# A change to a kernel

A Trainium2 kernel in raw Bass. Each change is traced through the code before it is run; then its result is given, and at the end why.

## The inputs

From the reference program:

~~~python
kernel_name = 'mk_dlrm_tower_d1_rec_r8_a25f33'
~~~

The reference program's inputs, by name, type and shape:

~~~text
dense_ctx: float32 [512, 16]
ids: int32 [512, 32]
tbl_0: float32 [125000, 64]
tbl_1: float32 [125000, 64]
tbl_2: float32 [125000, 64]
tbl_3: float32 [1250, 64]
tbl_4: float32 [1000, 64]
tbl_5: float32 [12500, 64]
tbl_6: float32 [12500, 64]
tbl_7: float32 [12500, 64]
tbl_8: float32 [1250, 64]
tbl_9: float32 [1250, 64]
tbl_10: float32 [1000, 64]
tbl_11: float32 [1250, 64]
tbl_12: float32 [1250, 64]
tbl_13: float32 [1000, 64]
tbl_14: float32 [1250, 64]
tbl_15: float32 [1250, 64]
tbl_16: float32 [1000, 64]
tbl_17: float32 [1250, 64]
tbl_18: float32 [1250, 64]
tbl_19: float32 [1000, 64]
tbl_20: float32 [1250, 64]
tbl_21: float32 [1250, 64]
tbl_22: float32 [1250, 64]
tbl_23: float32 [1250, 64]
tbl_24: float32 [1250, 64]
tbl_25: float32 [12500, 64]
tbl_26: float32 [1250, 64]
tbl_27: float32 [12500, 64]
tbl_28: float32 [12500, 64]
tbl_29: float32 [1250, 64]
tbl_30: float32 [12500, 64]
tbl_31: float32 [1250, 64]
W_top1: float32 [272, 512]
b_top1: float32 [512]
W_top2: float32 [512, 256]
b_top2: float32 [256]
W_top3: float32 [256, 1]
L0_rec_W0: float32 [128, 1024]
L0_rec_b0: float32 [128]
L0_rec_W1: float32 [128, 4096]
L0_rec_b1: float32 [128]
~~~

## The kernel

This version passes the check below.

~~~python
import concourse.bass as bass
from concourse import mybir
from contextlib import ExitStack
import numpy as np
B = 512
M = 32
D = 64
O = 128
HALF = M // 2
SHIFTS = 4
LAST = 4
QUART = HALF // 2
GRAM = QUART
OUTER, INNER, SQUARE, NEXT = 0, 16, 24, 32
NEAR = QUART * (QUART + 1) // 2
FAR = HALF
PAIRS = NEAR + 2 * FAR
COLS = PAIRS + GRAM + 1
VCOLS = NEAR + 1 + FAR
WIDE_Z = HALF + QUART
NEAR_X, FAR_X = QUART * WIDE_Z, QUART * HALF
UNIT = 32
SUB = UNIT // 2
GROUP = 8
UNITS = 4
CHUNK = UNIT * UNITS
CHUNKS = B // CHUNK
ALL = CHUNKS * UNITS
PER_GATHER = 128 // M
TILES = UNIT // PER_GATHER
NARROW = 2
BLOCKS = [(u, 2) for u in range(0, ALL - 2, 2)] + [(ALL - 2, 1), (ALL - 1, 1)]
TOP1, TOP2 = 512, 256
DENSE = 16
BANK = 512
W1_PARTS = (0, 2, 8, 16, 24, 32)
def build(nc, table, ids, base, w1t, w0p, w0x, w0g, cin_b, top1, top1d, top2, top3, b_top, dense, out):
    F32, I32 = mybir.dt.float32, mybir.dt.int32
    ALU, ACT = mybir.AluOpType, mybir.ActivationFunctionType
    with ExitStack() as ctx:
        def sb(name, cols, dt=F32):
            return ctx.enter_context(nc.sbuf_tensor(name, [128, cols], dt))
        def sem(name):
            return ctx.enter_context(nc.semaphore(name))
        def at(t, col, dims, part=0, parts=128):
            row = t[:, :].ap[0][0]
            return bass.AP(t[:, :].tensor, part * row + col, [[row, parts]] + dims)
        t_sb = sb("t_sb", 2 * COLS * CHUNK)
        coef = sb("coef", M * (NEAR_X + FAR_X))
        coef_t_at = COLS * CHUNK
        rows = sb("rows", UNITS * TILES * D)
        prod = [sb(f"prod{n}", SUB // 2 * 4 * COLS) for n in range(4)]
        xx = [sb(f"xx{n}", SUB * M) for n in range(2)]
        w1_sb = sb("w1_sb", M * O)
        w0g_sb = sb("w0g_sb", GRAM * O)
        ident = sb("ident", 128)
        stack = [sb(f"stack{n}", UNIT * n) for n in (1, 2)]
        acc_sb = [sb(f"acc_sb{n}", 2 * O) for n in range(2)]
        hid1 = [sb(f"hid1_{n}", TOP1) for n in range(2)]
        hid2 = [sb(f"hid2_{n}", TOP2) for n in range(2)]
        y_sb = sb("y_sb", B)
        cin_bias = sb("cin_bias", 4)
        top_bias = sb("top_bias", 6)
        top3_sb = sb("top3_sb", 2)
        idx = sb("idx", ALL * TILES, I32)
        cross = coef
        far_at = M * NEAR_X
        near_in, far_in = 0, 2 * 4 * (NEAR + 1)
        cross_in = far_in + 2 * 2 * 4 * FAR
        base_in = cross_in + 2 * 4 * QUART * WIDE_Z
        ids_in = base_in + idx.shape[1]
        w0p_at = coef_t_at + 128 * VCOLS
        w0x_at = w0p_at + 2 * 4 * VCOLS
        top1_at, top1d_at = 0, 2 * TOP1
        top2_at = top1d_at + TOP1
        dense_at = top2_at + 4 * TOP2
        z_at = dense_at + B
        psum = ctx.enter_context(nc.psum_tensor("psum", [128, 8 * BANK], F32))
        def bank(n, col=0, cols=BANK, part=0, parts=128):
            return psum[part:part + parts, n * BANK + col:n * BANK + col + cols]
        XT = (0, 6)
        ACC = 1
        TG = 2
        TOP = 7
        Z_BANK = [TOP] * 6 + [XT[0]] * 3
        C_BANKS = (TOP, ACC, TG, TG + 1)
        W_BANKS = (TG, TG + 1, TG + 2, TG + 3, ACC, TOP)
        ids_in_sb = sem("ids_in_sb")
        w0p_in_sb, w0x_in_sb = sem("w0p_in_sb"), sem("w0x_in_sb")
        w1_in_sb = [sem(f"w1_in_sb{n}") for n in range(len(W1_PARTS) - 1)]
        small_in_sb = sem("small_in_sb")
        top_in_sb = sem("top_in_sb")
        w0g_in_sb = sem("w0g_in_sb")
        idx_ready = sem("idx_ready")
        ident_zero, ident_ready = sem("ident_zero"), sem("ident_ready")
        gathered = [[sem(f"gathered{s}_{g}") for g in range(2)] for s in range(UNITS)]
        xt_done = sem("xt_done")
        xx_ready = sem("xx_ready")
        gram_ready = sem("gram_ready")
        prod_ready = sem("prod_ready")
        fills_ready = sem("fills_ready")
        w0_ready = sem("w0_ready")
        bias_ready = sem("bias_ready")
        t_done = sem("t_done")
        t_copied = [sem(f"t_copied{p}") for p in range(2)]
        packed = [sem(f"packed{b}") for b in range(len(BLOCKS))]
        block_done = sem("block_done")
        acc_copied = sem("acc_copied")
        z_done, z_copied = sem("z_done"), sem("z_copied")
        stack_ready = sem("stack_ready")
        u_done = sem("u_done")
        u_copied = sem("u_copied")
        fold_step = sem("fold_step")
        coef_tr = sem("coef_tr")
        coef_ready = [sem(f"coef_ready{n}") for n in range(2)]
        l1_done, l1_ready = sem("l1_done"), sem("l1_ready")
        l2_done, l2_ready = sem("l2_done"), sem("l2_ready")
        l3_done, l3_ready = sem("l3_done"), sem("l3_ready")
        stored = sem("stored")
        SLOTS = [(n, 2) for n in range(0, M, 2)]
        STEPS_W = (("near", 0), ("near", 1), ("far", 0), ("far", 1), ("near", 2), ("near", 3))
        for kind, n in STEPS_W:
            SLOTS += [(QUART * n + x, 2) for x in range(0, QUART, 2)] if kind == "near" else [(HALF * n + x, 4) for x in range(0, HALF, 4)]
        FIRST = M // 2
        V_GROUPS = -(-VCOLS // 4)
        COPIER = [n % 2 for n in range(V_GROUPS)]
        FOLD_ALL = 12
        TOP_DMAS = 6
        def wait(eng, s, n):
            if n > 0:
                eng.wait_ge(s, n)
        block = ctx.enter_context(nc.Block())
        def t_at(u):
            return u // UNITS % 2 * COLS * CHUNK + u % UNITS * UNIT
        BOTH, FIRST_GROUP, SECOND_GROUP = (0, 2), (0, 1), (1, 1)
        LAST_HALF = 2 * ALL - 1
        def copier(half, n):
            if half < 2 * NARROW or half == LAST_HALF - 1:
                return [(0, BOTH), (1, BOTH)] if n == 0 else []
            if half == LAST_HALF:
                return [(n, BOTH)]
            return [(1, FIRST_GROUP), (0, BOTH)] if n == 0 else [(1, SECOND_GROUP)]
        def copied(n, groups):
            halves = sum(copier(h, n) != [] for h in range(2 * NARROW, groups // 2))
            return (min(groups, 4 * NARROW) if n == 0 else 0) + halves
        def transpose_rows(pe, u, g):
            pe.wait_ge(gathered[u % UNITS][g], 16 * TILES // 2 * (u // UNITS + 1))
            for ready in (xx_ready, prod_ready):
                wait(pe, ready, 2 * (u - 1) + g + 1)
            for t in range(TILES // 4):
                c = (u % UNITS * TILES + TILES // 2 * g + 2 * t) * D
                last = pe.matmul(bank(XT[g], 128 * t, 128), rows[:, c:c + 2 * D], ident[:, :],
                                 is_transpose=True, start=True, stop=True)
            last.then_inc(xt_done, 1)
        def narrow_group(pe, u, v):
            g = v // 2
            p, x0 = prod[2 * (u % 2) + g], g * SUB // 2 * M
            for n in range(GROUP // 2):
                j = GROUP // 2 * (v % 2) + n
                x = x0 + j * M
                for k in range(2):
                    for e in range(2):
                        y = (4 * j + 2 * k + e) * COLS
                        for r in range(2):
                            last = pe.matmul(bank(TG + 2 * (v % 2) + r, n * COLS, COLS, 32 * (2 * e + k), M),
                                             xx[u % 2][D * r:D * (r + 1), x:x + M],
                                             p[D * r:D * (r + 1), y:y + COLS], start=True, stop=True)
            return last
        def wide_group(pe, u, v):
            g = v // 2
            p, x0 = prod[2 * (u % 2) + g], g * SUB // 2 * M
            for n in range(2):
                for i in range(2):
                    j = 4 * (v % 2) + 2 * i + n
                    x, y = x0 + j * M, 4 * j * COLS
                    for k in range(2):
                        for r in range(2):
                            last = pe.matmul(bank(TG + 2 * (v % 2) + r, 2 * n * COLS, 2 * COLS, 32 * (2 * i + k), M),
                                             xx[u % 2][D * r:D * (r + 1), x:x + M],
                                             p[D * r:D * (r + 1), y + 2 * k * COLS:y + 2 * (k + 1) * COLS],
                                             start=True, stop=True)
            return last
        def t_group(pe, u, v):
            if v % 2 == 0:
                pe.wait_ge(gram_ready, 2 * u + v // 2 + 1)
                pe.wait_ge(prod_ready, 2 * u + v // 2 + 1)
            for n in range(2 if u < NARROW or v % 2 == 0 else 0):
                wait(pe, t_copied[n], copied(n, 4 * u + v - (1 if u < NARROW else 0)))
            last = (narrow_group if u < NARROW else wide_group)(pe, u, v)
            last.then_inc(t_done, 1)
        def t_half(pe, u, g):
            t_group(pe, u, 2 * g)
            t_group(pe, u, 2 * g + 1)
        def narrow_copy(act, u, v):
            act.wait_ge(t_done, 4 * u + v + 1)
            src = at(psum, (TG + 2 * (v % 2)) * BANK, [[1, COLS], [BANK, 2], [COLS, GROUP // 2]])
            dst = at(t_sb, t_at(u) + v * GROUP // 2, [[CHUNK, COLS], [SUB, 2], [1, GROUP // 2]])
            act.activation(dst, src, ACT.Copy).then_inc(t_copied[0], 1)
        def wide_copy(eng, copy, n, u, g):
            mine = copier(2 * u + g, n)
            if not mine:
                return
            if u == UNITS and g == 0:
                eng.wait_ge(coef_tr, V_GROUPS)
            if u >= 2 * UNITS:
                eng.wait_ge(block_done, (u - 2 * UNITS) // 2 + 1)
            for p, (t, groups) in mine:
                eng.wait_ge(t_done, 4 * u + 2 * g + t + groups)
                for e in range(2):
                    src = at(psum, (TG + 2 * t) * BANK + e * COLS, [[1, COLS], [BANK, 2 * groups], [2 * COLS, 2]], D * p, D)
                    dst = at(t_sb, t_at(u) + g * SUB + GROUP * p + 4 * t, [[CHUNK, COLS], [2, 2 * groups], [1, 2]], D * e, D)
                    last = copy(dst, src)
            last.then_inc(t_copied[n], 1)
        def act_copy_t(act, u, g):
            if u < NARROW:
                narrow_copy(act, u, 2 * g)
                narrow_copy(act, u, 2 * g + 1)
            else:
                wide_copy(act, lambda o, i: act.activation(o, i, ACT.Copy), 0, u, g)
        def dve_copy_t(dve, u, g):
            wide_copy(dve, dve.tensor_copy, 1, u, g)
        def act_xx(act, u, g):
            act.wait_ge(xt_done, 2 * u + g + 1)
            wait(act, t_done, 4 * (u - 2) + 2 * (g + 1))
            x0 = g * SUB // 2 * M
            act.activation(xx[u % 2][:, x0:x0 + SUB // 2 * M], bank(XT[g], 0, SUB // 2 * M), ACT.Copy).then_inc(xx_ready, 1)
        def act_gram(act, u, g):
            act.wait_ge(xx_ready, 2 * u + g + 1)
            wait(act, t_done, 4 * (u - 2) + 2 * (g + 1))
            src = at(xx[u % 2], g * SUB // 2 * M, [[GRAM, 2 * SUB], [1, GRAM]])
            dst = at(prod[2 * (u % 2) + g], PAIRS, [[COLS, 2 * SUB], [1, GRAM]])
            act.activation(dst, src, ACT.Copy).then_inc(gram_ready, 1)
        def products(dve, u, g):
            p, x, x0 = prod[2 * (u % 2) + g], xx[u % 2], g * SUB // 2 * M
            dve.wait_ge(xt_done, 2 * u + g + 1)
            dve.wait_ge(xx_ready, 2 * u + g + 1)
            wait(dve, t_done, 4 * (u - 2) + 2 * (g + 1))
            def pairs(col, out, first, a, second, b):
                return dve.tensor_tensor(at(p, col, out), at(psum, XT[g] * BANK + a, first), at(x, x0 + b, second), ALU.mult)
            pairs(OUTER, [[COLS, 2 * SUB], [4, 4], [1, 4]], [[QUART, 2 * SUB], [1, 4], [0, 4]], 0,
                  [[QUART, 2 * SUB], [0, 4], [1, 4]], 4)
            pairs(INNER, [[COLS, 2 * SUB], [4, 2], [2, 2], [1, 2]], [[QUART, 2 * SUB], [4, 2], [1, 2], [0, 2]], 0,
                  [[QUART, 2 * SUB], [4, 2], [0, 2], [1, 2]], 2)
            pairs(SQUARE, [[COLS, 2 * SUB], [1, QUART]], [[QUART, 2 * SUB], [1, QUART]], 0,
                  [[QUART, 2 * SUB], [1, QUART]], 0)
            pairs(NEXT, [[COLS, 2 * SUB], [1, 4]], [[QUART, 2 * SUB], [2, 4]], 0, [[QUART, 2 * SUB], [2, 4]], 1)
            pairs(NEAR, [[COLS, 2 * SUB], [1, 2 * FAR]], [[HALF, SUB], [1, QUART], [0, QUART]], 0,
                  [[HALF, SUB], [0, QUART], [1, QUART]], QUART).then_inc(prod_ready, 1)
        Z_HALF, Z_QUART = (QUART, 0, 0, 0), (0, HALF, HALF, HALF)
        def w_bank(n):
            return W_BANKS[n % len(W_BANKS)]
        def w_bank_free(pe, n):
            wait(pe, u_copied, n - len(W_BANKS) + 1)
        def pair_products(pe, n):
            x0, count = SLOTS[n]
            w_bank_free(pe, n)
            if n == 0:
                pe.wait_ge(w0_ready, 1)
            for x in range(x0, x0 + count):
                if x in W1_PARTS:
                    pe.wait_ge(w1_in_sb[W1_PARTS.index(x)], 16)
                last = pe.matmul(bank(w_bank(n), (x - x0) * 4 * VCOLS, 4 * VCOLS), w1_sb[:, x * O:(x + 1) * O],
                                 at(t_sb, w0p_at + x // HALF * 4 * VCOLS, [[1, 4 * VCOLS]]), start=True, stop=True)
            last.then_inc(u_done, 1)
        def near_products(pe, n):
            x0, count = SLOTS[n]
            w_bank_free(pe, n)
            if n == FIRST:
                pe.wait_ge(w0_ready, 2)
            for x in range(x0, x0 + count):
                last = pe.matmul(bank(w_bank(n), (x - x0) * NEAR_X, NEAR_X), w1_sb[:, x * O:(x + 1) * O],
                                 at(t_sb, w0x_at + x // QUART * NEAR_X, [[1, NEAR_X]]), start=True, stop=True)
            last.then_inc(u_done, 1)
        def far_products(pe, n):
            x0, count = SLOTS[n]
            w_bank_free(pe, n)
            q = x0 // QUART ^ 1
            for x in range(x0, x0 + count):
                last = pe.matmul(bank(w_bank(n), (x - x0) * FAR_X, FAR_X), w1_sb[:, x * O:(x + 1) * O],
                                 at(t_sb, w0x_at + q * NEAR_X + Z_HALF[q], [[WIDE_Z, QUART], [1, HALF]]), start=True, stop=True)
            last.then_inc(u_done, 1)
        def copy_pairs(act, n):
            act.wait_ge(u_done, n + 1)
            src = at(psum, w_bank(n) * BANK, [[4 * VCOLS, 2], [VCOLS, 4], [1, VCOLS]])
            dst = at(t_sb, coef_t_at + SLOTS[n][0], [[1, 2], [M, 4], [128, VCOLS]])
            act.activation(dst, src, ACT.Copy).then_inc(u_copied, 1)
        def copy_cross(act, n):
            x0, count = SLOTS[n]
            c, size = (x0 * NEAR_X, 2 * NEAR_X) if count == 2 else (far_at + x0 * FAR_X, 4 * FAR_X)
            act.wait_ge(u_done, n + 1)
            act.activation(cross[:, c:c + size], bank(w_bank(n), 0, size), ACT.Copy).then_inc(u_copied, 1)
        def add_cross(dve, col, block, field, dims, src, src_dims):
            dst = coef_t_at + col * 128 + M * block + field
            return dve.tensor_tensor(at(t_sb, dst, dims), at(t_sb, dst, dims), at(cross, src, src_dims), ALU.add)
        def near_parts(q):
            k, e = divmod(q, 2)
            if q in (0, 3):
                return [(0, QUART if q == 0 else 0, WIDE_Z)]
            return [(Z_HALF[q], HALF * (1 - k), HALF), (Z_QUART[q], HALF * k + QUART * (1 - e), QUART)]
        def fold_near(dve, q, second):
            YS, XS, block, x = WIDE_Z, NEAR_X, 2 * (q % 2) + q // 2, q * QUART
            for z, f, n in near_parts(q):
                def add(col, dims, x_n, y_n, strides):
                    return add_cross(dve, col, block, f, [[128 * d, c] for d, c in dims] + [[1, n]],
                                     (x + x_n) * XS + y_n * YS + z, [[d, c] for d, (_, c) in zip(strides, dims)] + [[1, n]])
                add(OUTER, [(4, 4), (1, 4)], *((4, 0, (YS, XS)) if second else (0, 4, (XS, YS))))
                for m in (0, 4):
                    add(INNER + m, [(2, 2), (1, 2)], *((m + 2, m, (YS, XS)) if second else (m, m + 2, (XS, YS))))
                last = add(NEXT, [(1, 4)], *((1, 0) if second else (0, 1)), (2 * XS + 2 * YS,))
                if not second:
                    last = add(SQUARE, [(1, QUART)], 0, 0, (XS + YS,))
            last.then_inc(fold_step, 1)
        def fold_far(dve, k, second):
            def add(col, blocks, dims, x, a, src_dims):
                block = [[M * (blocks[1] - blocks[0]), len(blocks)]]
                return add_cross(dve, NEAR + 1 + col, blocks[0], HALF * (1 - k), block + dims + [[1, HALF]],
                                 far_at + (HALF * k + x) * FAR_X + a * HALF, src_dims + [[1, HALF]])
            for half in range(1 if k == 0 else 2):
                blocks, step = ((0, 1, 2, 3), 2) if k == 0 else ((1 - half, 3 - half), 4)
                if second:
                    for n in range(2):
                        last = add(n * QUART, blocks, [[128, QUART]], QUART, 2 * half + n, [[step * HALF, len(blocks)], [FAR_X, QUART]])
                else:
                    last = add(0, blocks, [[128, FAR]], 2 * half, 0, [[step * FAR_X, len(blocks)], [HALF, FAR]])
            last.then_inc(fold_step, 1)
        def copied_w(dve, step):
            dve.wait_ge(u_copied, FIRST + 4 * (step + 1))
        def transpose_coef(pe, n):
            if n == 0:
                pe.wait_ge(fold_step, FOLD_ALL)
            if n >= 4:
                pe.wait_ge(coef_ready[COPIER[n - 4]], COPIER[:n - 3].count(COPIER[n - 4]))
            for i in range(4 * n, min(4 * n + 4, VCOLS)):
                c = coef_t_at + i * 128
                last = pe.matmul(bank(C_BANKS[n % 4], (i - 4 * n) * 128, 128), t_sb[:, c:c + 128],
                                 ident[:, :], is_transpose=True, start=True, stop=True)
            last.then_inc(coef_tr, 1)
        def copy_coef(eng, copy, n):
            c = min(4, VCOLS - 4 * n) * O
            eng.wait_ge(coef_tr, n + 1)
            copy(coef[:, 4 * n * O:4 * n * O + c], bank(C_BANKS[n % 4], 0, c)).then_inc(coef_ready[COPIER[n]], 1)
        PARTS = (0, 13, 25, NEAR + 1, VCOLS)
        T_COL = [*range(NEAR), COLS - 1, *range(NEAR, NEAR + FAR)]
        def pack(sp, b):
            u, units = BLOCKS[b]
            for n in range(2):
                wait(sp, t_copied[n], copied(n, 4 * (u + units)))
            for e in range(2):
                for k in range(2):
                    dims = [[CHUNK, FAR], [1, units * UNIT]]
                    c, p = t_at(u) + NEAR * CHUNK, 2 * M * e + HALF * (1 - k)
                    sp.dma_start(at(t_sb, c, dims, p + M * (1 - k), HALF),
                                 at(t_sb, c + FAR * CHUNK, dims, p + M * k, HALF)).then_inc(packed[b], 16)
        def contract(pe, b, part):
            u, units = BLOCKS[b]
            if part == 0:
                for n in range(2):
                    wait(pe, t_copied[n], copied(n, 4 * (u + units)))
                wait(pe, acc_copied, b)
                for i in range(GRAM):
                    contract_tile(pe, b, i, GRAM, 0, PAIRS + i, w0g_sb[:, i * O:(i + 1) * O])
            if part == 3:
                pe.wait_ge(packed[b], 4 * 16)
            for i in range(PARTS[part], PARTS[part + 1]):
                last = contract_tile(pe, b, i, VCOLS, 1, T_COL[i], coef[:, i * O:(i + 1) * O])
            if part == 3:
                last.then_inc(block_done, 1)
        def contract_tile(pe, b, i, n, half, col, w):
            u, units = BLOCKS[b]
            width = units * UNIT
            places = 128 // width
            c, j = t_at(u) + col * CHUNK, i % places * width
            return pe.matmul(bank(ACC, half * O, O, j, width), t_sb[:, c:c + width], w,
                             start=i < places, stop=i >= n - places, tile_position=(0, j))
        def copy_acc(eng, copy, b):
            eng.wait_ge(block_done, b + 1)
            wait(eng, z_done, b - 1)
            copy(acc_sb[b % 2][:, :], bank(ACC, 0, 2 * O)).then_inc(acc_copied, 1)
        def z_out(b, n):
            width = BLOCKS[b][1] * UNIT
            return bank(Z_BANK[b], 2 * O + n * width, width)
        def sum_z(pe, b):
            if b == 0:
                pe.wait_ge(stack_ready, 2)
            pe.wait_ge(acc_copied, b + 1)
            if Z_BANK[b] == TOP:
                wait(pe, l3_ready, b // 2)
            wait(pe, z_copied, b)
            for n in range(2):
                last = pe.matmul(z_out(b, n), acc_sb[b % 2][:, n * O:(n + 1) * O], stack[BLOCKS[b][1] - 1][:, :],
                                 start=True, stop=True)
            last.then_inc(z_done, 1)
        def copy_z(act, b):
            act.wait_ge(z_done, b + 1)
            u, units = BLOCKS[b]
            for n in range(2):
                last = act.activation(at(w1_sb, z_at + n * B + u * UNIT, [[1, units * UNIT]]), z_out(b, n),
                                      ACT.Identity, bias=cin_bias[:, 2 + n:3 + n])
            last.then_inc(z_copied, 1)
        END = CHUNKS - 1
        L1_LAST = [bank(TG + j, 0, CHUNK) for j in range(TOP1 // 128)]
        L2_LAST = [bank(XT[0], 0, CHUNK), bank(ACC, 0, CHUNK)]
        L3_LAST = bank(TG, 0, CHUNK, 0, 1)
        Z_BLOCKS = [sum(u < UNITS * (c + 1) for u, units in BLOCKS) for c in range(CHUNKS)]
        def l1_out(c, j):
            return L1_LAST[j] if c == END else bank(TOP, j * CHUNK, CHUNK)
        def l2_out(c, j):
            return L2_LAST[j] if c == END else bank(TOP, j * CHUNK, CHUNK)
        def l3_out(c):
            return L3_LAST if c == END else bank(TOP, 2 * CHUNK, CHUNK, 0, 1)
        def l1(pe, c):
            if c == 0:
                pe.wait_ge(top_in_sb, TOP_DMAS * 16)
            def dense_part(j):
                pe.matmul(l1_out(c, j), w1_sb[:, top1d_at + 128 * j:top1d_at + 128 * (j + 1)],
                          w1_sb[:, dense_at + c * CHUNK:dense_at + (c + 1) * CHUNK], start=True, stop=False)
            for j in range(TOP1 // 128 if c == END else 0):
                dense_part(j)
            pe.wait_ge(z_copied, Z_BLOCKS[c])
            for j in range(TOP1 // 128):
                if c < END:
                    dense_part(j)
                for n in range(2):
                    w, z = top1_at + n * TOP1 + 128 * j, z_at + n * B + c * CHUNK
                    last = pe.matmul(l1_out(c, j), w1_sb[:, w:w + 128], w1_sb[:, z:z + CHUNK], start=False, stop=(n == 1))
                if c == END or j == TOP1 // 128 - 1:
                    last.then_inc(l1_done, 1)
        def l1_relu(act, c):
            for j in range(TOP1 // 128):
                act.wait_ge(l1_done, c + 1 + (j if c == END else 0))
                act.activation(hid1[c % 2][:, j * CHUNK:(j + 1) * CHUNK], l1_out(c, j), ACT.Relu,
                               bias=top_bias[:, j:j + 1]).then_inc(l1_ready, 1)
        def l2(pe, c):
            for j in range(TOP2 // 128):
                for n in range(TOP1 // 128):
                    if j == 0 and (c == END or n == 0):
                        pe.wait_ge(l1_ready, TOP1 // 128 * c + (n + 1 if c == END else TOP1 // 128))
                    w = top2_at + n * TOP2 + 128 * j
                    last = pe.matmul(l2_out(c, j), w1_sb[:, w:w + 128], hid1[c % 2][:, n * CHUNK:(n + 1) * CHUNK],
                                     start=(n == 0), stop=(n == 3))
                if c == END or j == TOP2 // 128 - 1:
                    last.then_inc(l2_done, 1)
        def l2_relu(act, c):
            for j in range(TOP2 // 128):
                act.wait_ge(l2_done, c + 1 + (j if c == END else 0))
                act.activation(hid2[c % 2][:, j * CHUNK:(j + 1) * CHUNK], l2_out(c, j), ACT.Relu,
                               bias=top_bias[:, 4 + j:5 + j]).then_inc(l2_ready, 1)
        def l3(pe, c):
            for n in range(TOP2 // 128):
                if c == END or n == 0:
                    pe.wait_ge(l2_ready, TOP2 // 128 * c + (n + 1 if c == END else TOP2 // 128))
                last = pe.matmul(l3_out(c), top3_sb[:, n:n + 1], hid2[c % 2][:, n * CHUNK:(n + 1) * CHUNK],
                                 start=(n == 0), stop=(n == 1))
            last.then_inc(l3_done, 1)
        def copy_y(act, c):
            act.wait_ge(l3_done, c + 1)
            act.activation(y_sb[0:1, c * CHUNK:(c + 1) * CHUNK], l3_out(c), ACT.Copy).then_inc(l3_ready, 1)
        EVEN = 12
        def top_step(u, n):
            c = (u - n) // UNITS
            return c if 0 <= c < END - 1 and u == UNITS * c + n else None
        @block.sync
        def _(sp):
            sp.dma_start(at(t_sb, ids_in, [[1, idx.shape[1]]]).bitcast(I32), ids).then_inc(ids_in_sb, 16)
            sp.dma_start(at(t_sb, near_in, [[1, cross_in - near_in]]), w0p).then_inc(w0p_in_sb, 16)
            for n, (x0, x1) in enumerate(zip(W1_PARTS, W1_PARTS[1:])):
                sp.dma_start(w1_sb[:, x0 * O:x1 * O], w1t[:, x0 * O:x1 * O]).then_inc(w1_in_sb[n], 16)
            sp.dma_start(at(t_sb, cross_in, [[1, base_in - cross_in]]), w0x).then_inc(w0x_in_sb, 16)
            sp.dma_start(cin_bias[:, 0:2], cin_b).then_inc(small_in_sb, 16)
            sp.dma_start(top_bias[:, :], b_top).then_inc(small_in_sb, 16)
            sp.dma_start(w0g_sb[:, :], w0g).then_inc(w0g_in_sb, 16)
            sp.wait_ge(u_done, len(SLOTS))
            sp.dma_start(top3_sb[:, :], top3).then_inc(top_in_sb, 16)
            pack(sp, 0)
            sp.wait_ge(t_done, 4 * 3)
            sp.dma_start(w1_sb[:, top1_at:top1_at + TOP1], top1[:, 0:TOP1]).then_inc(top_in_sb, 16)
            sp.wait_ge(t_done, 4 * 4)
            sp.dma_start(w1_sb[:, top1_at + TOP1:top1_at + 2 * TOP1], top1[:, TOP1:2 * TOP1]).then_inc(top_in_sb, 16)
            pack(sp, 1)
            sp.wait_ge(t_done, 4 * 5)
            sp.dma_start(w1_sb[:, top2_at:top2_at + 4 * TOP2], top2).then_inc(top_in_sb, 16)
            sp.wait_ge(t_done, 4 * 6)
            sp.dma_start(w1_sb[:, top1d_at:top1d_at + TOP1], top1d).then_inc(top_in_sb, 16)
            sp.dma_start(w1_sb[:, dense_at:dense_at + B], dense).then_inc(top_in_sb, 16)
            for b in range(2, len(BLOCKS)):
                pack(sp, b)
            sp.wait_ge(l3_ready, CHUNKS)
            sp.dma_start(out, y_sb[0:1, :]).then_inc(stored, 16)
            sp.wait_ge(stored, 16)
        @block.gpsimd
        def _(pool):
            pool.memset(ident[:, :], 0.0).then_inc(ident_zero, 1)
            pool.wait_ge(ident_zero, 1)
            pool.affine_select(out=ident[:, :], in_=ident[:, :], compare_op=ALU.not_equal, fill=1.0, base=0,
                               pattern=[[-1, 128]], channel_multiplier=1).then_inc(ident_ready, 1)
            pool.wait_ge(idx_ready, 1)
            for u in range(ALL):
                s = u % UNITS
                for n in range(TILES):
                    if u >= UNITS and n % (TILES // 2) == 0:
                        pool.wait_ge(xt_done, 2 * (u - UNITS) + n // (TILES // 2) + 1)
                    c = (s * TILES + n) * D
                    g = u * TILES + n
                    pool.indirect_dma_start(rows[:, c:c + D], None, table[:, :],
                                            bass.IndirectOffsetOnAxis(ap=idx[:, g:g + 1], axis=0))\
                        .then_inc(gathered[s][n // (TILES // 2)], 16)
        @block.tensor
        def _(pe):
            pe.wait_ge(ident_ready, 1)
            for n in range(10):
                pe.matmul(bank(TG, 0, 128), ident[:, :], ident[:, :], start=True, stop=True)
            for n in range(FIRST):
                if n == 9:
                    transpose_rows(pe, 0, 0)
                pair_products(pe, n)
            transpose_rows(pe, 0, 1)
            for step, (kind, _) in enumerate(STEPS_W):
                for n in range(FIRST + 4 * step, FIRST + 4 * (step + 1)):
                    (near_products if kind == "near" else far_products)(pe, n)
                    if n in (FIRST + 6, FIRST + 10):
                        transpose_rows(pe, 1, (FIRST + 6, FIRST + 10).index(n))
                    if n == FIRST + 21:
                        transpose_rows(pe, 2, 0)
            pe.wait_ge(u_copied, len(SLOTS))
            pe.wait_ge(fills_ready, 1)
            for u in range(NARROW):
                t_half(pe, u, 0)
                t_half(pe, u, 1)
            transpose_rows(pe, 2, 1)
            for n in range(V_GROUPS):
                if n == C_BANKS.index(TG):
                    pe.wait_ge(t_copied[0], copied(0, 4 * NARROW - 1))
                transpose_coef(pe, n)
            for n in range(2):
                wait(pe, coef_ready[n], COPIER.count(n))
            pe.wait_ge(w0g_in_sb, 16)
            for u in range(2, EVEN):
                b = u // 2 - 1
                for g in range(2):
                    if b == 0:
                        contract(pe, b, 2 * (u % 2) + g)
                    if u < EVEN - 1:
                        transpose_rows(pe, u + 1, g)
                    t_half(pe, u, g)
                    if u == EVEN - 1:
                        transpose_rows(pe, u + 1, g)
                    if b > 0:
                        contract(pe, b, 2 * (u % 2) + g)
                    if g == 0 and top_step(u, 7) is not None:
                        l1(pe, top_step(u, 7))
                    if g == 1 and top_step(u, 7) is not None:
                        l2(pe, top_step(u, 7))
                    if g == 0 and top_step(u, 8) is not None:
                        l3(pe, top_step(u, 8))
                if u % 2 == 0 and b >= 1:
                    sum_z(pe, b - 1)
            t_half(pe, 12, 0)
            l3(pe, 1)
            contract(pe, 5, 0)
            transpose_rows(pe, 13, 0)
            sum_z(pe, 4)
            t_half(pe, 12, 1)
            contract(pe, 5, 1)
            contract(pe, 5, 2)
            transpose_rows(pe, 13, 1)
            t_half(pe, 13, 0)
            contract(pe, 5, 3)
            transpose_rows(pe, 14, 0)
            sum_z(pe, 5)
            t_half(pe, 13, 1)
            l1(pe, 2)
            transpose_rows(pe, 14, 1)
            t_half(pe, 14, 0)
            contract(pe, 6, 0)
            contract(pe, 6, 1)
            transpose_rows(pe, 15, 0)
            t_half(pe, 14, 1)
            contract(pe, 6, 2)
            transpose_rows(pe, 15, 1)
            contract(pe, 6, 3)
            t_half(pe, 15, 0)
            for part in range(4):
                contract(pe, 7, part)
            t_half(pe, 15, 1)
            sum_z(pe, 6)
            l2(pe, 2)
            contract(pe, 8, 0)
            contract(pe, 8, 1)
            sum_z(pe, 7)
            contract(pe, 8, 2)
            l3(pe, 2)
            contract(pe, 8, 3)
            sum_z(pe, 8)
            l1(pe, 3)
            l2(pe, 3)
            l3(pe, 3)
        @block.scalar
        def _(act):
            def plain(o, i):
                return act.activation(o, i, ACT.Copy)
            act.dma_start(at(t_sb, base_in, [[1, idx.shape[1]]]).bitcast(I32), base).then_inc(ids_in_sb, 16)
            for n in range(FIRST):
                if n == 9:
                    act_xx(act, 0, 0)
                    act_gram(act, 0, 0)
                copy_pairs(act, n)
            act_xx(act, 0, 1)
            act_gram(act, 0, 1)
            for n in range(FIRST, len(SLOTS)):
                if n in (FIRST + 7, FIRST + 11):
                    act_xx(act, 1, (FIRST + 7, FIRST + 11).index(n))
                    act_gram(act, 1, (FIRST + 7, FIRST + 11).index(n))
                copy_cross(act, n)
            def copies(u, g):
                act_copy_t(act, u, g)
            def fields_in(u, g):
                act_xx(act, u, g)
                act_gram(act, u, g)
            for u in range(NARROW):
                copies(u, 0)
                copies(u, 1)
                fields_in(2, u)
            for n in range(V_GROUPS):
                if COPIER[n] == 0:
                    copy_coef(act, plain, n)
            act.wait_ge(bias_ready, 1)
            for u in range(2, EVEN):
                if u % 2 == 0 and u >= 4:
                    copy_acc(act, plain, u // 2 - 2)
                for g in range(2):
                    if u < EVEN - 1:
                        fields_in(u + 1, g)
                        copies(u, g)
                    else:
                        copies(u, g)
                        fields_in(u + 1, g)
                    if g == 0 and top_step(u, 7) is not None:
                        l1_relu(act, top_step(u, 7))
                    if g == 1 and top_step(u, 7) is not None:
                        l2_relu(act, top_step(u, 7))
                    if g == 0 and top_step(u, 8) is not None:
                        copy_y(act, top_step(u, 8))
                if u % 2 == 0 and u >= 4:
                    copy_z(act, u // 2 - 2)
            copy_acc(act, plain, 4)
            copies(12, 0)
            copy_y(act, 1)
            fields_in(13, 0)
            copy_z(act, 4)
            copies(12, 1)
            fields_in(13, 1)
            copies(13, 0)
            copy_acc(act, plain, 5)
            fields_in(14, 0)
            copy_z(act, 5)
            copies(13, 1)
            fields_in(14, 1)
            l1_relu(act, 2)
            copies(14, 0)
            fields_in(15, 0)
            copies(14, 1)
            fields_in(15, 1)
            copy_acc(act, plain, 6)
            copies(15, 0)
            copies(15, 1)
            copy_z(act, 6)
            l2_relu(act, 2)
            copy_z(act, 7)
            copy_y(act, 2)
            copy_z(act, 8)
            l1_relu(act, 3)
            l2_relu(act, 3)
            copy_y(act, 3)
        @block.vector
        def _(dve):
            dve.wait_ge(ids_in_sb, 32)
            n = idx.shape[1]
            dve.tensor_tensor(idx[:, :], at(t_sb, ids_in, [[1, n]]).bitcast(I32),
                              at(t_sb, base_in, [[1, n]]).bitcast(I32), ALU.add).then_inc(idx_ready, 1)
            dve.wait_ge(w0p_in_sb, 16)
            for n, c, w, by in ((NEAR + 1, 0, near_in, 0), (FAR, NEAR + 1, far_in, 4 * FAR)):
                size = 4 * n * (2 if by else 1)
                last = dve.tensor_tensor(at(t_sb, w0p_at + c, [[4 * VCOLS, 2], [VCOLS, 4], [1, n]]),
                                         at(t_sb, w, [[by, 2], [n, 4], [1, n]]),
                                         at(t_sb, w + size, [[by, 2], [n, 4], [1, n]]), ALU.add)
            last.then_inc(w0_ready, 1)
            for n in range(8):
                last = dve.memset(at(prod[n // 2], COLS * (1 + SUB * (n % 2)) - 1, [[COLS, SUB]]), 1.0)
            last.then_inc(fills_ready, 1)
            dve.wait_ge(fills_ready, 1)
            products(dve, 0, 0)
            dve.wait_ge(w0x_in_sb, 16)
            n = 4 * QUART * WIDE_Z
            dve.tensor_tensor(at(t_sb, w0x_at, [[1, n]]), at(t_sb, cross_in, [[1, n]]),
                              at(t_sb, cross_in + n, [[1, n]]), ALU.add).then_inc(w0_ready, 1)
            products(dve, 0, 1)
            dve.wait_ge(ident_ready, 1)
            dve.tensor_tensor(stack[1][:, :], ident[:, 0:2 * UNIT], ident[:, 2 * UNIT:4 * UNIT], ALU.add)\
                .then_inc(stack_ready, 1)
            dve.wait_ge(stack_ready, 1)
            dve.tensor_tensor(stack[0][:, :], stack[1][:, 0:UNIT], stack[1][:, UNIT:2 * UNIT], ALU.add)\
                .then_inc(stack_ready, 1)
            dve.wait_ge(small_in_sb, 32)
            dve.tensor_scalar(cin_bias[:, 2:4], cin_bias[:, 0:2], float(D), None, ALU.mult).then_inc(bias_ready, 1)
            copied_w(dve, 0)
            fold_near(dve, 0, False)
            dve.wait_ge(fold_step, 1)
            fold_near(dve, 0, True)
            copied_w(dve, 1)
            fold_near(dve, 1, False)
            dve.wait_ge(fold_step, 3)
            fold_near(dve, 1, True)
            products(dve, 1, 0)
            products(dve, 1, 1)
            copied_w(dve, 2)
            fold_far(dve, 0, False)
            dve.wait_ge(fold_step, 5)
            fold_far(dve, 0, True)
            copied_w(dve, 3)
            fold_far(dve, 1, False)
            dve.wait_ge(fold_step, 7)
            fold_far(dve, 1, True)
            copied_w(dve, 4)
            fold_near(dve, 2, False)
            dve.wait_ge(fold_step, 9)
            fold_near(dve, 2, True)
            copied_w(dve, 5)
            fold_near(dve, 3, False)
            dve.wait_ge(fold_step, 11)
            fold_near(dve, 3, True)
            for n in range(V_GROUPS):
                if COPIER[n] == 1:
                    copy_coef(dve, dve.tensor_copy, n)
            products(dve, 2, 0)
            products(dve, 2, 1)
            for u in range(2, ALL - 1):
                for g in range(2):
                    dve_copy_t(dve, u, g)
                    products(dve, u + 1, g)
            copy_acc(dve, dve.tensor_copy, 7)
            dve_copy_t(dve, ALL - 1, 0)
            dve_copy_t(dve, ALL - 1, 1)
            copy_acc(dve, dve.tensor_copy, 8)
def _near():
    out = np.zeros((2, 2, NEAR, 2), np.int64)
    for e in range(2):
        for k in range(2):
            at = [(a, 4 + b) for a in range(4) for b in range(4)]
            at += [(4 * n + a, 4 * n + 2 + b) for n in range(2) for a in range(2) for b in range(2)]
            at += [(h, h) for h in range(QUART)] + [(2 * h, 2 * h + 1) for h in range(4)]
            out[e, k] = np.array(at) + HALF * k + QUART * e
    return out.reshape(4, NEAR, 2)
def _far():
    out = np.zeros((2, 2, 2, FAR, 2), np.int64)
    for x_half in range(2):
        k = 1 - x_half
        for e in range(2):
            for half in range(2):
                a = QUART // 2 * e + 2 * half
                out[x_half, e, k ^ half] = [(HALF * k + a + m // QUART, HALF * k + QUART + m % QUART) for m in range(FAR)]
    return out.reshape(2, 4, FAR, 2)
def _cross():
    out = np.zeros((4, QUART, WIDE_Z, 2), np.int64)
    for q in range(4):
        other = [HALF * (1 - q // 2) + n for n in range(HALF)]
        near = [(q ^ 1) * QUART + n for n in range(QUART)]
        for y in range(QUART):
            out[q, y] = [(q * QUART + y, z) for z in (near + other if q == 0 else other + near)]
    return out
def kernel(**inputs):
    import concourse.bacc as bacc
    from concourse import mybir as _mybir
    from concourse.bass_utils import run_bass_kernel_spmd
    a = {name: np.asarray(x) for name, x in inputs.items()}
    tables = [a[f"tbl_{f}"] for f in range(M)]
    starts = np.cumsum([0] + [t.shape[0] for t in tables])[:-1].astype(np.int32)
    ids = np.concatenate([
        a["ids"][:NARROW * UNIT].reshape(NARROW, 2, TILES // 2, PER_GATHER, M).transpose(3, 4, 0, 2, 1).reshape(128, -1),
        a["ids"][NARROW * UNIT:].reshape(-1, 2, 2, 2, 2, 2, M).transpose(2, 5, 6, 0, 1, 3, 4).reshape(128, -1)], axis=1)
    base = np.ascontiguousarray(np.broadcast_to(np.tile(starts, PER_GATHER)[:, None], ids.shape))
    w0 = a["L0_rec_W0"].reshape(O, M, M)
    w1 = a["L0_rec_W1"].reshape(O, M, O)
    def both(at):
        return np.stack([w0[:, at[..., 0], at[..., 1]], w0[:, at[..., 1], at[..., 0]]], axis=1)
    near = _near()
    w0n = np.zeros((O, 2, 4, NEAR + 1), w0.dtype)
    w0n[..., :NEAR] = both(near)
    w0n[:, 1, :, :NEAR][:, near[..., 0] == near[..., 1]] = 0
    w0n[:, 0, 0, NEAR] = a["L0_rec_b0"]
    w0p = np.concatenate([w0n.reshape(O, -1), both(_far()).reshape(O, -1)], axis=1)
    w0x = both(_cross())
    w0g = w0.reshape(O, M, 2, 2, GRAM).transpose(3, 2, 1, 4, 0).reshape(128, GRAM * O)
    arrays = {
        "table": np.concatenate(tables, axis=0),
        "ids": ids,
        "base": base,
        "w1t": w1.transpose(2, 1, 0).reshape(O, M * O),
        "w0p": w0p,
        "w0x": w0x.reshape(O, -1),
        "w0g": w0g,
        "cin_b": np.stack([a["L0_rec_b0"], a["L0_rec_b1"]], axis=1),
        "top1": a["W_top1"][:2 * O].reshape(2, O, TOP1).transpose(1, 0, 2).reshape(O, -1),
        "top1d": np.pad(a["W_top1"][2 * O:], ((0, 128 - DENSE), (0, 0))),
        "top2": a["W_top2"].reshape(4, 128, TOP2).transpose(1, 0, 2).reshape(128, -1),
        "top3": a["W_top3"].reshape(2, 128).T,
        "b_top": np.concatenate([a["b_top1"].reshape(4, 128), a["b_top2"].reshape(2, 128)], axis=0).T,
        "dense": np.pad(a["dense_ctx"].T, ((0, 128 - DENSE), (0, 0))),
    }
    arrays = {name: np.ascontiguousarray(x) for name, x in arrays.items()}
    nc = bacc.Bacc("TRN2", target_bir_lowering=False, num_devices=1)
    args = [nc.dram_tensor(name, x.shape, _mybir.dt.from_np(x.dtype), kind="ExternalInput").ap()
            for name, x in arrays.items()]
    out = nc.dram_tensor("out", (4, B // 4), _mybir.dt.float32, kind="ExternalOutput").ap()
    build(nc, *args, out)
    r = run_bass_kernel_spmd(nc, [arrays], core_ids=[0])
    return r.results[0]["out"].reshape(B, 1)
~~~

## The check

Each version is built for the chip and then run in the instruction-level simulator with its race detector on. The run must end, and the outputs must be finite and agree with the reference within bounds. A version can fail by a data race, a semaphore race, a deadlock, NaN or inf, wrong values, a read of memory that it has not written, or a refusal by the build. The simulator fills memory that was never written with NaN and refuses most reads of bytes that still belong to an earlier tile.

## Change 1, to the kernel above

~~~diff
--- before.py
+++ after.py
@@ -82,7 +82,6 @@
         ACC = 1
         TG = 2
         TOP = 7
-        Z_BANK = [TOP] * 6 + [XT[0]] * 3
         C_BANKS = (TOP, ACC, TG, TG + 1)
         W_BANKS = (TG, TG + 1, TG + 2, TG + 3, ACC, TOP)
         ids_in_sb = sem("ids_in_sb")
@@ -378,13 +377,12 @@
             copy(acc_sb[b % 2][:, :], bank(ACC, 0, 2 * O)).then_inc(acc_copied, 1)
         def z_out(b, n):
             width = BLOCKS[b][1] * UNIT
-            return bank(Z_BANK[b], 2 * O + n * width, width)
+            return bank(TOP, 2 * O + n * width, width)
         def sum_z(pe, b):
             if b == 0:
                 pe.wait_ge(stack_ready, 2)
             pe.wait_ge(acc_copied, b + 1)
-            if Z_BANK[b] == TOP:
-                wait(pe, l3_ready, b // 2)
+            wait(pe, l3_ready, min(b // 2, END))
             wait(pe, z_copied, b)
             for n in range(2):
                 last = pe.matmul(z_out(b, n), acc_sb[b % 2][:, n * O:(n + 1) * O], stack[BLOCKS[b][1] - 1][:, :],
@@ -455,7 +453,7 @@
         def copy_y(act, c):
             act.wait_ge(l3_done, c + 1)
             act.activation(y_sb[0:1, c * CHUNK:(c + 1) * CHUNK], l3_out(c), ACT.Copy).then_inc(l3_ready, 1)
-        EVEN = 12
+        EVEN = 10
         def top_step(u, n):
             c = (u - n) // UNITS
             return c if 0 <= c < END - 1 and u == UNITS * c + n else None
@@ -539,11 +537,8 @@
                 for g in range(2):
                     if b == 0:
                         contract(pe, b, 2 * (u % 2) + g)
-                    if u < EVEN - 1:
-                        transpose_rows(pe, u + 1, g)
+                    transpose_rows(pe, u + 1, g)
                     t_half(pe, u, g)
-                    if u == EVEN - 1:
-                        transpose_rows(pe, u + 1, g)
                     if b > 0:
                         contract(pe, b, 2 * (u % 2) + g)
                     if g == 0 and top_step(u, 7) is not None:
@@ -554,42 +549,56 @@
                         l3(pe, top_step(u, 8))
                 if u % 2 == 0 and b >= 1:
                     sum_z(pe, b - 1)
+            t_half(pe, 10, 0)
+            contract(pe, 4, 0)
+            contract(pe, 4, 1)
+            transpose_rows(pe, 11, 0)
+            t_half(pe, 10, 1)
+            contract(pe, 4, 2)
+            sum_z(pe, 3)
+            contract(pe, 4, 3)
+            l1(pe, 1)
+            transpose_rows(pe, 11, 1)
+            t_half(pe, 11, 0)
+            l2(pe, 1)
+            sum_z(pe, 4)
+            t_half(pe, 11, 1)
+            l3(pe, 1)
+            transpose_rows(pe, 12, 0)
+            contract(pe, 5, 0)
+            contract(pe, 5, 1)
+            transpose_rows(pe, 12, 1)
             t_half(pe, 12, 0)
-            l3(pe, 1)
-            contract(pe, 5, 0)
+            contract(pe, 5, 2)
+            contract(pe, 5, 3)
+            t_half(pe, 12, 1)
             transpose_rows(pe, 13, 0)
-            sum_z(pe, 4)
-            t_half(pe, 12, 1)
-            contract(pe, 5, 1)
-            contract(pe, 5, 2)
+            sum_z(pe, 5)
+            l1(pe, 2)
+            t_half(pe, 13, 0)
             transpose_rows(pe, 13, 1)
-            t_half(pe, 13, 0)
-            contract(pe, 5, 3)
+            l2(pe, 2)
+            t_half(pe, 13, 1)
             transpose_rows(pe, 14, 0)
-            sum_z(pe, 5)
-            t_half(pe, 13, 1)
-            l1(pe, 2)
-            transpose_rows(pe, 14, 1)
-            t_half(pe, 14, 0)
+            l3(pe, 2)
             contract(pe, 6, 0)
             contract(pe, 6, 1)
+            t_half(pe, 14, 0)
+            transpose_rows(pe, 14, 1)
+            contract(pe, 6, 2)
+            contract(pe, 6, 3)
+            t_half(pe, 14, 1)
             transpose_rows(pe, 15, 0)
-            t_half(pe, 14, 1)
-            contract(pe, 6, 2)
+            sum_z(pe, 6)
+            for part in range(3):
+                contract(pe, 7, part)
+            t_half(pe, 15, 0)
             transpose_rows(pe, 15, 1)
-            contract(pe, 6, 3)
-            t_half(pe, 15, 0)
+            contract(pe, 7, 3)
+            t_half(pe, 15, 1)
+            sum_z(pe, 7)
             for part in range(4):
-                contract(pe, 7, part)
-            t_half(pe, 15, 1)
-            sum_z(pe, 6)
-            l2(pe, 2)
-            contract(pe, 8, 0)
-            contract(pe, 8, 1)
-            sum_z(pe, 7)
-            contract(pe, 8, 2)
-            l3(pe, 2)
-            contract(pe, 8, 3)
+                contract(pe, 8, part)
             sum_z(pe, 8)
             l1(pe, 3)
             l2(pe, 3)
@@ -628,12 +637,8 @@
                 if u % 2 == 0 and u >= 4:
                     copy_acc(act, plain, u // 2 - 2)
                 for g in range(2):
-                    if u < EVEN - 1:
-                        fields_in(u + 1, g)
-                        copies(u, g)
-                    else:
-                        copies(u, g)
-                        fields_in(u + 1, g)
+                    fields_in(u + 1, g)
+                    copies(u, g)
                     if g == 0 and top_step(u, 7) is not None:
                         l1_relu(act, top_step(u, 7))
                     if g == 1 and top_step(u, 7) is not None:
@@ -642,31 +647,43 @@
                         copy_y(act, top_step(u, 8))
                 if u % 2 == 0 and u >= 4:
                     copy_z(act, u // 2 - 2)
+            copy_acc(act, plain, 3)
+            copies(10, 0)
+            fields_in(11, 0)
+            copies(10, 1)
+            copy_z(act, 3)
             copy_acc(act, plain, 4)
+            l1_relu(act, 1)
+            fields_in(11, 1)
+            copies(11, 0)
+            l2_relu(act, 1)
+            copy_z(act, 4)
+            copies(11, 1)
+            copy_y(act, 1)
+            fields_in(12, 0)
+            fields_in(12, 1)
             copies(12, 0)
-            copy_y(act, 1)
+            copy_acc(act, plain, 5)
+            copies(12, 1)
             fields_in(13, 0)
-            copy_z(act, 4)
-            copies(12, 1)
+            copy_z(act, 5)
+            l1_relu(act, 2)
+            copies(13, 0)
             fields_in(13, 1)
-            copies(13, 0)
-            copy_acc(act, plain, 5)
+            l2_relu(act, 2)
+            copies(13, 1)
             fields_in(14, 0)
-            copy_z(act, 5)
-            copies(13, 1)
+            copy_y(act, 2)
+            copies(14, 0)
             fields_in(14, 1)
-            l1_relu(act, 2)
-            copies(14, 0)
+            copy_acc(act, plain, 6)
+            copies(14, 1)
             fields_in(15, 0)
-            copies(14, 1)
+            copy_z(act, 6)
+            copies(15, 0)
             fields_in(15, 1)
-            copy_acc(act, plain, 6)
-            copies(15, 0)
             copies(15, 1)
-            copy_z(act, 6)
-            l2_relu(act, 2)
             copy_z(act, 7)
-            copy_y(act, 2)
             copy_z(act, 8)
             l1_relu(act, 3)
             l2_relu(act, 3)
~~~

### Trace

**Step 1. The diff in order.**
- Hunk 1 deletes `Z_BANK`. Blocks 6 to 8 had used bank `XT[0]` = 0.
- Hunk 2 puts `z_out` in `TOP` (bank 7) for every block. `sum_z` now always runs `wait(pe, l3_ready, min(b // 2, END))`.
- Hunk 3 changes `EVEN` from 12 to 10, so the PE and ACT loops stop after u = 9, and `top_step` no longer sees u = 11.
- Hunk 4 always issues `transpose_rows(pe, u + 1, g)` before `t_half(pe, u, g)` in the PE loop. It touches XT banks 0 and 6.
- Hunk 5 is a new hand-written PE tail for units 10 to 15. It touches ACC, TG.., TOP, `t_done`, `block_done`, `z_done` and l1/l2/l3.
- Hunk 6 makes the ACT loop always run `fields_in(u + 1, g)` and then `copies(u, g)`.
- Hunk 7 is a new ACT tail. SP, DVE and pool code are untouched.

**Step 2. Constants.** `ALL` = 16. `BLOCKS` is (0,2), (2,2), ..., (12,2), (14,1), (15,1), nine in all. `Z_BLOCKS` = 2, 4, 6, 9, and `END` = 3. No code that remains in the printed diff uses `Z_BANK`, so the deletion leaves no dangling name.

**Step 3. Use of bank 7.** `l1_out(c, j)` for c < 3 covers columns 0 to 511. `l2_out` covers 0 to 255. `l3_out` covers 256 to 383 on partition 0. `z_out` with width 64 covers 256 to 383. z and the top layers therefore overlap, and order must come from semaphores. `l1` waits `z_copied` at `Z_BLOCKS[c]`, and `sum_z` waits `l3_ready`. The new bound is 0,0,1,1,2,2,3,3,3 for b = 0..8. Who supplies each value has to be found in queue order.

**Step 4. The loop, first, middle and last trips.** At u = 2, b = 0, the order is contract, then transpose of unit 3, then t_half, as before. At u = 4 comes `sum_z(pe, 0)`, at u = 6 `sum_z(pe, 1)`, and at u = 8 `sum_z(pe, 2)`. `top_step(7, 7)` gives c = 0, so l1(0) and l2(0) run at u = 7. `top_step(8, 8)` gives 0, so l3(0) runs at u = 8, g = 0. `sum_z(2)` at the end of u = 8 needs `l3_ready` ≥ 1. ACT runs `copy_y(act, 0)` at u = 8, g = 0, after `copies(8, 0)`, whose t_done increment PE has already issued. That wait is met.

At u = 9 the PE issues transposes of unit 10 and block 3 parts 2 and 3, so `block_done` reaches 4. ACT runs fields_in(10, 0) and (10, 1), so `xx_ready` and `gram_ready` reach 22.

**Step 5. Tail, unit 10.** `t_half(pe, 10, 0)` needs `gram_ready` 21, `prod_ready` 21 and the copies of half (9, 1). DVE issues products(10, 1) at its u = 9, so all are supplied. `contract(pe, 4, 0)` waits `acc_copied` ≥ 4. ACT's first tail call is `copy_acc(act, plain, 3)`, which waits `block_done` ≥ 4 and `z_done` ≥ 2; both were reached. The `t_copied` waits of contract(4, 0) need copies through unit 9, which are past.

`transpose_rows(pe, 11, 0)` needs `xx_ready` and `prod_ready` at 2·10 + 0 + 1 = 21, present. `t_half(pe, 10, 1)` waits gram 22. Its odd groups do not wait for copies, but group v = 2 does: copied(n, 42) needs copies of half (10, 0), given by `copies(10, 0)` and the DVE's matching call.

`sum_z(pe, 3)` needs `acc_copied` 4, `l3_ready` 1 and `z_copied` 3. copy_z(2) ran at ACT u = 8. Then `contract(pe, 4, 3)` waits `packed[4]` at 64. SP's pack(4) waits only for copies through unit 9, and its earlier `t_done` waits are 4·6 or less. `block_done` becomes 5.

**Step 6. l1(1) and unit 11.** `l1(pe, 1)` waits `z_copied` ≥ 4. ACT reaches `copy_z(act, 3)` after `copies(10, 1)`, which needs t_done 44 from t_half(10, 1); that was issued. So l1(1) goes, and its overwrite of the z columns comes after `copy_z(3)` has read them. ACT then does `copy_acc(act, plain, 4)` (block_done 5, z_done 3, both met), making `acc_copied` 5, and `l1_relu(act, 1)` makes `l1_ready` 8.

`transpose_rows(pe, 11, 1)` needs `xx_ready` and `prod_ready` 22, met. `t_half(pe, 11, 0)` needs gram 23 and prod 23, from fields_in(11, 0) and DVE products(11, 0), plus copies of (10, 1). All are issued. `l2(pe, 1)` waits `l1_ready` ≥ 8, met, so its writes to columns 0 to 255 follow the relu reads. `l2_done` becomes 2.

**Step 7. The next PE call.** It is `sum_z(pe, 4)`, followed by `t_half(pe, 11, 1)` and `l3(pe, 1)`. Its first two waits are:
- `acc_copied` ≥ 5: met.
- `wait(pe, l3_ready, min(b // 2, END))` with b = 4: the bound is 2.

Who can raise `l3_ready` to 2? Its only incrementer is `copy_y`, once per chunk. `copy_y(act, 0)` gave 1. `copy_y(act, 1)` begins with `act.wait_ge(l3_done, c + 1)`, that is 2. `l3_done` is raised only by `last.then_inc(l3_done, 1)` in `l3`. l3(0) gave 1, and l3(1) stands two calls later on the same PE stream. A blocked wait holds the PE instructions behind it.

Could the loop have run l3(1) already? `top_step(u, 8)` would return 1 only at u = 12, and the loop ends at 9. Could l3(1) be hoisted? The Trainium skill's TensorE page allows only LDWEIGHTS to be pulled ahead of in-flight matmuls, while matmuls stay in program order; nothing moves past this wait. PE stays at `sum_z(4)`.

**Step 8. The other side.** ACT proceeds through fields_in(11, 1), `copies(11, 0)` and `l2_relu(act, 1)`, then stands at `copy_z(act, 4)`, which waits `z_done` ≥ 5. That increment belongs to the blocked `sum_z(4)`. Even without it, `copy_y(act, 1)` would lack `l3_done` 2. DVE does products(11, 1), then waits for `t_done` of half (11, 1), behind the same block. SP stops in a pack or at `l3_ready` 4. No engine can release another.

**Step 9. Remaining places.** For b = 5 the bound is again 2, and it comes after l3(1) in the list. For b = 6 the bound is 3, and `sum_z(pe, 6)` follows `l3(pe, 2)`, with `copy_y(act, 2)` before `copy_z(act, 6)` on ACT. For b = 7 and 8 it is also 3. Only b = 4 is out of order. In the code reached before it, the new overlaps in bank 7 are ordered by `z_copied`, `l1_ready` and `l3_ready`, and `acc_sb` reuse by `z_done`. No race was found ahead of the stop.

**Step 10. Weighing.** The cycle is PE `sum_z(4)` → `l3_ready` 2 → ACT `copy_y(1)` → `l3_done` 2 → PE `l3(1)` behind `sum_z(4)`. It depends on no timing and exists on every schedule. The forecast is a deadlock while chunk 1's top layers are being processed.

Verdict before the run: it deadlocks (chance of passing: 2 in 100).

### Result

The version deadlocked.

~~~text
DeadlockException: Deadlock detected!
simulate(): machine quiescent with 7 timeline(s) still parked — deadlock:
  Core 0: PE waits for ACT, ACT waits for PE.
  Core 0: PE is stuck at I-2226 (EventSemaphore, just before kernel.py:388): l3_ready (Sem157) is 1 and must be >= 2. ACT I-3364 (Activation, kernel.py:455) would add 1, but comes 7 instructions after I-3354, where ACT is stuck; 2 more instructions would add to it.
  Core 0: ACT is stuck at I-3354 (Activation, kernel.py:395): z_done (Sem143) is 4 and must be >= 5. PE I-2228 (Matmult, kernel.py:388) would add 1, but comes 2 instructions after I-2226, where PE is stuck; 4 more instructions would add to it.
  Core 0: PL is stuck at I-3994 (EventSemaphore, just after kernel.py:502): barrier_Pool_Activation_PE_DVE_SP_gather (Sem96) is 0 and must be >= 4. ACT I-3985 (Drain, just after kernel.py:455) would add 1, but comes 105 instructions after I-3354, where ACT is stuck; 3 more instructions would add to it.
  Core 0: SP is stuck at I-104 (EventSemaphore, just before kernel.py:351): t_copied0 (Sem130) is 27 and must be >= 28. ACT I-3362 (Activation, kernel.py:218) would add 1, but comes 6 instructions after I-3354, where ACT is stuck; 8 more instructions would add to it.
  Core 0: DVE is stuck at I-3880 (EventSemaphore, just before kernel.py:238): xt_done (Sem122) is 24 and must be >= 25. PE I-2272 (Matmult, kernel.py:151) would add 1, but comes 41 instructions after I-2226, where PE is stuck; 7 more instructions would add to it.
~~~

## Trying a fix

Steps 7 and 8 found it: I-2226 is sum_z(4), needing l3_ready 2; I-3354 is copy_z(4), needing z_done 5 ahead of I-3364, copy_y(1). Both queues need reordering: sum_z(4) behind l3(1), and copy_z(4) behind copy_y(1). Moving either alone leaves the cycle.

~~~diff
--- before.py
+++ after.py
@@ -562,7 +562,7 @@
             t_half(pe, 11, 0)
             l2(pe, 1)
-            sum_z(pe, 4)
             t_half(pe, 11, 1)
             l3(pe, 1)
+            sum_z(pe, 4)
             transpose_rows(pe, 12, 0)
             contract(pe, 5, 0)
@@ -658,7 +658,7 @@
             copies(11, 0)
             l2_relu(act, 1)
-            copy_z(act, 4)
             copies(11, 1)
             copy_y(act, 1)
+            copy_z(act, 4)
             fields_in(12, 0)
             fields_in(12, 1)
~~~

t_half(11, 1) and l3(1) precede sum_z(4), so ACT can finish copies(11, 1) and copy_y(1), raise l3_ready to 2, and only then wait for z_done 5. The bank 7 overlap stays ordered by the kept l3_ready wait. The risk is a later mismatch that the stop hid, but the recount finds every supplier ahead: l1(2) gets z_copied 6, sum_z(6) gets l3_ready 3, and sum_z(7) gets acc_copied 8 from DVE. A pass is expected. Chance of passing: 93 in 100.

The patched version passed the check.

The run confirms that the reordered version completes with correct values and no race report; it was not run on a chip. Moving `sum_z(pe, 4)` and `copy_z(act, 4)` cures the fault, with the `l3_ready` wait kept. It gives up issuing the block 4 sum ahead of `t_half(pe, 11, 1)`. Neither move was run alone, so "Moving either alone leaves the cycle" rests on the code.

## Why change 1 failed

The increments that a wait needs must not come from calls that are held back by that wait, directly or through another engine. In `sum_z`, the bound for block 4 asks for the second `copy_y`. It guards columns 256 to 383 of bank `TOP`, which the z sums share with the top layers. The original kernel has the same bound, but issues `l3(pe, 1)` before `sum_z(pe, 4)` and `copy_y(act, 1)` before `copy_z(act, 4)`. By the code a chip would hang too: the waits form a cycle (the failing version was not run there).

The trace in hindsight. The forecast was right, by the real cause. Step 7 decided it, with the bound 2 for b = 4 against `l3(pe, 1)` two calls later.

Step 8 is false on DVE: "then waits for `t_done` of half (11, 1)". After `dve_copy_t(dve, 11, 0)` the next call is `products(dve, 12, 0)`, which waits `xt_done` ≥ 2·12 + 0 + 1 = 25. The message shows 24 there.

The same step left SP open, "in a pack or at `l3_ready` 4". The message shows `t_copied0` 27 of 28. The 28 is 8 plus the 20 halves 4 to 23, which is the wait in `pack(sp, 5)`.

Step 8's ACT stop at `copy_z(act, 4)` is confirmed. Step 9's finding that only b = 4 is out of order agrees with the pass of the patched version.

To carry over. When a hand-written engine order is rearranged, place each semaphore wait's bound beside the call that supplies that count, and follow what stands ahead of that call in its own queue and what each of those calls waits for. No such path may lead back to the first wait.
